# A change to a kernel

A Trainium2 kernel in raw Bass. Each change is traced through the code before it is run; then its result is given, and at the end why.

## The inputs

From the reference program:

~~~python
kernel_name = 'mk_adj_preln_d2_adj_512_1dd73d'
~~~

The reference program's inputs, by name, type and shape:

~~~text
x: float32 [128, 128, 512]
adj: float32 [128, 128, 128]
L0_gnn_W: float32 [8, 512, 64]
L0_gnn_b: float32 [8, 64]
L0_gnn_a_self: float32 [8, 64]
L0_gnn_a_neigh: float32 [8, 64]
L1_gnn_W1: float32 [1024, 512]
L1_gnn_b1: float32 [1024]
L1_gnn_gamma: float32 [1024]
L1_gnn_beta: float32 [1024]
L1_gnn_W2: float32 [512, 1024]
L1_gnn_b2: float32 [512]
~~~

## The kernel

This version passes the check below. Parts that the changes do not touch are left out, as marked.

~~~python
import concourse.bass as bass
from concourse import mybir
from contextlib import ExitStack
F32 = mybir.dt.float32
F32R = mybir.dt.float32r
ALU = mybir.AluOpType
ACT = mybir.ActivationFunctionType
X = mybir.AxisListType.X
P = 128
AHEAD = 5
UNROLL = 4
EPS = 1e-5
SLOPE = 0.2
ABSENT = -float(2 ** 36)
TINY = 1e-30
class Graph:
    def __init__(self, base, loop=None):
        self.base, self.loop = base, loop
    def plus(self, n):
        return Graph(self.base + n, self.loop)
    def within(self, total):
        return self.loop is not None or 0 <= self.base < total
    def slot(self, ring):
        return self.base % ring
    def has(self, back):
        return self.loop is not None or self.base >= back
    def count(self, back=0, per=1):
        n = (self.base + 1 - back) * per
        return n if self.loop is None else self.loop * (UNROLL * per) + n
    def uses(self, ring, per):
        n = (self.base // ring + 1) * per
        return n if self.loop is None else self.loop * (UNROLL // ring * per) + n
def turns(eng, turn, total, before={}):
    loops = (total - AHEAD - 3) // UNROLL
    for t in range(-AHEAD, 2):
        if t in before:
            before[t]()
        turn(Graph(t))
    with eng.Fori(0, loops) as k:
        for u in range(2, UNROLL + 2):
            turn(Graph(u, k))
    for t in range(2 + loops * UNROLL, total + 2):
        turn(Graph(t))
def gnn_two_layers(nc, x, xT, adj2, W0T, b0, a_self, a_neigh, W1T, b1, gammaT, betaT, W2T, b2, out):
    NG, N, D = x.shape
    HEADS = a_self.shape[0]
    UN = D // HEADS
    DH = W1T.shape[1]
    DC, HC = D // P, DH // P
    HALF = 512
    HH = HEADS // 2
    CB = HC // 2
    UE = UN + 1
    D2 = D // 2
    EW = 2 * HEADS
    SELF = HEADS + 2
    ROWS = HEADS + 1
    ctx = ExitStack()
    with ctx:
        def sb(name, shape, dt=F32):
            return ctx.enter_context(nc.sbuf_tensor(name, shape, dt))
        def sem(name):
            return ctx.enter_context(nc.semaphore(name))
        W0_hi, W0_lo = (sb(n, [P, DC, 2, D2 + EW], F32R) for n in ("W0_hi", "W0_lo"))
# ... lines 65 to 86 left out
        G = sb("G", [P, 4, N + 2])
# ... lines 88 to 108 left out
        att = sb("att", [P, HEADS, N])
        att_low = sb("att_low", [P, HEADS, N])
        neg_max = sb("neg_max", [P, HEADS])
        attT = sb("attT", [P, HEADS, N])
        rden = sb("rden", [P, HEADS])
        x1 = sb("x1", [P, 2, D])
# ... lines 115 to 124 left out
        def bank(name, n=1):
            return ctx.enter_context(nc.psum_tensor(name, [P, n * HALF], F32))
        p_w1a = bank("p_w1a")
# ... lines 128 to 136 left out
        s_in = [sem(f"s_in{i}") for i in range(4)]
        s_xT = [sem(f"s_xT{i}") for i in range(2)]
        s_out = [sem(f"s_out{i}") for i in range(2)]
        s_vectors, s_small = sem("s_vectors"), sem("s_small")
        s_raw = [sem(f"s_raw{i}") for i in range(5)]
        k_ones, k_ident = sem("k_ones"), sem("k_ident")
        k_prod_self, k_prod_neigh, k_pulled, k_wa_hi, k_wa_lo, k_e_pad = (sem("k_" + n) for n in ("prod_self", "prod_neigh", "pulled", "wa_hi", "wa_lo", "e_pad"))
        k_hi, k_lo0, k_lo1, k_lo2 = sem("k_hi"), sem("k_lo0"), sem("k_lo1"), sem("k_lo2")
        k_sums, k_sums_sb, k_mean, k_mean_sb, k_cent = sem("k_sums"), sem("k_sums_sb"), sem("k_mean"), sem("k_mean_sb"), sem("k_cent")
        s_stats0, s_mv0, s_ve0, s_rs0, s_xc = (sem("s_" + n) for n in ("stats0", "mv0", "ve0", "rs0", "xc"))
        s_h0_hi, s_h0_lo, s_feats, s_feats_sb = (sem("s_" + n) for n in ("h0_hi", "h0_lo", "feats", "feats_sb"))
        s_e_blk, s_es_low, s_eT, s_en_out, s_en_bc, s_u = (sem("s_" + n) for n in ("e_blk", "es_low", "eT", "en_out", "en_bc", "u"))
        s_mask, s_max, s_neg_s, s_neg_m, s_shifts, s_att = (sem("s_" + n) for n in ("mask", "max", "neg_s", "neg_m", "shifts", "att"))
# ... lines 150 to 156 left out
        en_rows = nc.dram_tensor("en_rows", [ROWS, N], F32, kind="Internal").ap()
        r_blocks = nc.dram_tensor("r_blocks", [P, DH], F32, kind="Internal").ap()
        block = ctx.enter_context(nc.Block())
        W0v, W1v, W2v = (w.rearrange("(c p) n -> p c n", p=P) for w in (W0T, W1T, W2T))
        PIECES = [
# ... lines 162 to 166 left out
        ]
        def piece(n):
            return raw[:, n % 4, :].rearrange("p (c n) -> p c n", c=4)
        def as_laid(n):
            return piece(n) if n else raw[:, 0, :].rearrange("p (c b n) -> p c b n", c=4, b=2)
        SMALL = 5
        a_bc = h
        wa_raw = x1[:, 0, 0:2 * DC * HEADS].rearrange("p (a c n) -> p a c n", a=2, c=DC)
        prod_self = att[:, :, :].rearrange("p h n -> p (h n)")
        prod_neigh = [attT[:, :, :].rearrange("p h n -> p (h n)")[:, 0:D], attT[:, :, :].rearrange("p h n -> p (h n)")[:, D:2 * D],
                      u[:, 1, 0:HH, :].rearrange("p h n -> p (h n)"), u[:, 1, HH:HEADS, :].rearrange("p h n -> p (h n)")]
        sums_sb, mean_sb = z, raw[:, 2, 0:D]
        @block.sync
        def _(sp):
            def nth(g):
                return g.base if g.loop is None else g.loop * UNROLL + g.base
            def load_x(g):
                sp.dma_start(x_in[:, g.slot(4), :], x[bass.ds(nth(g), 1), :, :].rearrange("a p d -> p (a d)")).then_inc(s_in[g.slot(4)], 16)
            def load_adj(g):
                if g.has(4):
                    sp.wait_ge(s_inc, g.count(4))
                    sp.wait_ge(s_mask, g.count(4))
                    sp.wait_ge(s_row, g.count(4))
                sp.dma_start(adj_in[:, g.slot(4), :, :], adj2[bass.ds(nth(g), 1), :, :, :].rearrange("a p t n -> p (a t) n")).then_inc(s_in[g.slot(4)], 16)
            def load(g):
                load_x(g)
                load_adj(g)
            def load_xT(g):
                if g.has(2):
                    sp.wait_ge(s_xc, g.count(2))
                sp.dma_start(xT_in[:, g.slot(2), :, :],
                             xT[bass.ds(nth(g), 1), :, :, :].rearrange("a p c n -> p (a c) n")).then_inc(s_xT[g.slot(2)], 16)
            def load_piece(n):
                if n == 4:
                    sp.wait_ge(k_prod_self, DC)
                    sp.wait_ge(k_prod_neigh, DC)
                    sp.wait_ge(k_lo0, 1)
                sp.dma_start(piece(n), PIECES[n][0]).then_inc(s_raw[n], 16)
            def bc(v, n):
                return v.rearrange("(a n) -> a n", a=1).broadcast_to([P, n])
            load(Graph(0))
            load_xT(Graph(0))
            load_piece(0)
            sp.dma_start(a_bc[:, 0, :], bc(a_self.rearrange("h u -> (h u)"), D)).then_inc(s_vectors, 16)
            sp.dma_start(a_bc[:, 1, :], bc(a_neigh.rearrange("h u -> (h u)"), D)).then_inc(s_vectors, 16)
            load(Graph(1))
            load_xT(Graph(1))
            def turn(t):
                g = t.plus(4)
                if g.within(NG) and (g.loop is not None or g.base >= 2):
                    load_xT(g)
                if t.plus(5).within(NG) and (t.loop is not None or t.base >= -1):
                    load_adj(t.plus(5))
                if g.within(NG + 2):
                    sp.wait_ge(s_eT, g.count())
                    for q in range(4):
                        sp.dma_start(en_rows[:, 32 * q:32 * (q + 1)], eT[32 * q:32 * q + ROWS, :]).then_inc(s_en_out, 16)
                    sp.wait_ge(s_en_out, g.count(per=64))
                    sp.dma_start(u[:, g.slot(2), :, :].rearrange("p h n -> p (h n)"),
                                 en_rows.rearrange("(a h) n -> a (h n)", a=1).broadcast_to([P, ROWS * N])).then_inc(s_en_bc, 16)
                g = t.plus(-2)
                if g.within(NG):
                    sp.wait_ge(s_y_sb, g.count())
                    sp.dma_start(out[bass.ds(nth(g), 1), :, :].rearrange("a p d -> p (a d)"), y[:, g.slot(2), :]).then_inc(s_out[g.slot(2)], 16)
                g = t
                if g.within(NG):
                    sp.wait_ge(s_rB, g.count())
                    sp.dma_start(r_blocks[:, :], rB).then_inc(s_rB_out, 16)
                    sp.wait_ge(s_rB_out, g.count(per=16))
                    for c in range(4):
                        sp.dma_start(rT[32 * c:32 * (c + 1), :].rearrange("a (k q b) -> a k q b", q=4, b=32),
                                     r_blocks.rearrange("(q a) (k c b) -> c a k q b", q=4, c=4, b=32)[c]).then_inc(s_rT, 16)
            def setup_rest():
                sp.dma_start(b0_bc[:, :], bc(b0.rearrange("h u -> (h u)"), D)).then_inc(s_small, 16)
                load(Graph(2))
                sp.dma_start(gamma_beta[:, 0, :], gammaT).then_inc(s_small, 16)
                sp.dma_start(gamma_beta[:, 1, :], betaT).then_inc(s_small, 16)
                load_piece(1)
                load_piece(2)
                load(Graph(3))
                sp.dma_start(b1_bc[:, :], bc(b1, DH)).then_inc(s_small, 16)
                sp.dma_start(b2_bc[:, :], bc(b2, D)).then_inc(s_small, 16)
                load_piece(3)
            def setup_last():
                load_piece(4)
            turns(sp, turn, NG, {-3: setup_rest, -2: setup_last})
            for i in range(2):
                sp.wait_ge(s_out[i], 16 * (NG // 2))
        @block.gpsimd
        def _(pool):
            nc.gpsimd.memset(ident[:, :], 0.0).then_inc(k_ones, 1)
            nc.gpsimd.memset(ones[:, :], 1.0).then_inc(k_ones, 1)
            nc.gpsimd.memset(halfpow[:, :], -0.5).then_inc(k_ones, 1)
            nc.gpsimd.memset(eps[:, :], EPS).then_inc(k_ones, 1)
            nc.gpsimd.memset(neg_one[:, :], -1.0).then_inc(k_ones, 1)
            nc.gpsimd.memset(absent[:, :], ABSENT).then_inc(k_ones, 1)
            nc.gpsimd.memset(G[:, 3, N:N + 2], 1.0).then_inc(k_ones, 1)
            nc.gpsimd.memset(feats[:, :, :, UN:UE], 1.0).then_inc(k_ones, 1)
            pool.wait_ge(k_ones, 8)
            nc.gpsimd.affine_select(out=ident[:, :], in_=ident[:, :], compare_op=ALU.not_equal, fill=1.0,
                                    base=0, pattern=[[-1, P]], channel_multiplier=1).then_inc(k_ident, 1)
            def split_rest(n, his, lo):
                pool.wait_ge(k_hi, his)
                nc.gpsimd.tensor_tensor(PIECES[n][2], as_laid(n), PIECES[n][1], ALU.subtract).then_inc(lo, 1)
            def setup_w0():
                pool.wait_ge(s_raw[0], 16)
                pool.wait_ge(s_vectors, 32)
                for c in range(DC):
                    nc.gpsimd.tensor_tensor(prod_neigh[c], piece(0)[:, c, :], a_bc[:, 1, :], ALU.mult).then_inc(k_prod_neigh, 1)
                split_rest(0, 1, k_lo0)
            def setup_w2():
                for n in (3, 4):
                    split_rest(n, n + 1, k_lo2)
            def rstd(g, mv, ve, rs, s_mv, s_ve, s_rs):
                pool.wait_ge(s_mv, g.count())
                nc.gpsimd.tensor_tensor(ve[:, :], mv[:, 1:2], eps[:, :], ALU.add).then_inc(s_ve, 1)
                pool.wait_ge(s_ve, g.count())
                nc.gpsimd.tensor_tensor(rs, ve[:, :], halfpow[:, :], ALU.pow).then_inc(s_rs, 1)
            def turn(t):
                g = t.plus(2)
                if g.within(NG):
                    pool.wait_ge(s_mask, g.count())
                    pool.wait_ge(s_en_bc, g.plus(2).count(per=16))
                    nc.gpsimd.tensor_tensor(u[:, g.slot(2), 0:HEADS, :], u[:, g.slot(2), 0:HEADS, :],
                                            mask[:, :].unsqueeze(1).broadcast_to([P, HEADS, N]), ALU.add).then_inc(s_u, 1)
                g = t.plus(4)
                if g.within(NG):
# ... lines 294 to 297 left out
                    nc.gpsimd.tensor_tensor(xc[:, :, :], xT_in[:, g.slot(2), :, :],
                                            u[:, g.slot(2), HEADS, :].unsqueeze(1).broadcast_to([P, DC, N]),
                                            ALU.subtract).then_inc(s_xc, 1)
                g = t
                if g.within(NG):
                    if g.has(2):
                        pool.wait_ge(s_z, g.count(2))
                    pool.wait_ge(s_ve2, g.count())
                    nc.gpsimd.tensor_tensor(rs2[:, g.slot(2):g.slot(2) + 1], ve2[:, :], halfpow[:, :], ALU.pow).then_inc(s_rs2, 1)
                    s, s4 = g.slot(2), g.slot(4)
                    if g.plus(2).within(NG):
                        pool.wait_ge(s_shifts, g.plus(2).count())
                    pool.wait_ge(s_hs, g.count())
                    pool.wait_ge(s_x1, g.count())
                    nc.gpsimd.tensor_tensor(rest[s4], x1[:, s, :], rest[s4], ALU.add).then_inc(s_xh, 1)
                    if g.base == 0:
                        pool.wait_ge(s_small, SMALL * 16)
                    pool.wait_ge(s_xh, g.count())
                    nc.gpsimd.tensor_tensor(rest[s4], rest[s4], b2_bc[:, :], ALU.add).then_inc(s_rest, 1)
                g = t.plus(1)
                if g.within(NG):
# ... lines 319 to 321 left out
                    pool.wait_ge(s_ve1, g.count())
                    nc.gpsimd.tensor_tensor(rs1[:, :], ve1[:, :], halfpow[:, :], ALU.pow).then_inc(s_rs1, 1)
                g = t.plus(2)
                if g.within(NG):
# ... lines 326 to 328 left out
                    nc.gpsimd.tensor_tensor(beT[:, 0:N], inc[:, g.slot(2), 1, :],
                                            inv[:, g.plus(-1).slot(4), 1:2].broadcast_to([P, N]), ALU.mult).then_inc(s_beT, 1)
                    nc.gpsimd.tensor_copy(beT[:, N:N + 1], adj_in[:, g.slot(4), 1, 0:1]).then_inc(s_row, 1)
                g = t.plus(-1)
                if g.within(NG):
# ... lines 334 to 336 left out
                    nc.gpsimd.tensor_tensor(G_lo[:, :], G[:, g.slot(4), 0:N], G_hi[:, :],
                                            ALU.subtract).then_inc(s_G_lo, 1)
                    pool.wait_ge(s_z_hi, g.count())
                    nc.gpsimd.tensor_tensor(z_lo[:, :], z[:, :], z_hi[:, :], ALU.subtract).then_inc(s_z_lo, 1)
                g = t.plus(5)
                if g.within(NG):
                    if g.has(1):
                        pool.wait_ge(s_rs0, g.count(1))
                    if g.has(4):
                        pool.wait_ge(s_feats_sb, g.count(4, per=2))
                        pool.wait_ge(s_es_low, g.count(4))
                    rstd(g, mv0, ve0, rs0[:, g.slot(4):g.slot(4) + 1], s_mv0, s_ve0, s_rs0)
            turns(pool, turn, NG, {-3: setup_w0, 0: setup_w2})
        @block.scalar
        def _(act):
            def rounded(n):
                act.wait_ge(s_raw[n], 16)
                if n >= 3:
                    act.wait_ge(k_cent, n - 2)
                nc.scalar.activation(PIECES[n][1], as_laid(n), ACT.Copy).then_inc(k_hi, 1)
            def copy_sums():
                act.wait_ge(k_sums, 1)
                nc.scalar.activation(sums_sb[0:2, :], p_w1a[0:2, :], ACT.Copy).then_inc(k_sums_sb, 1)
            def copy_means():
                act.wait_ge(k_mean, 2)
                act.wait_ge(k_lo1, 2)
                nc.scalar.activation(mean_sb, p_w1a[:, :], ACT.Copy, scale=1.0 / DH).then_inc(k_mean_sb, 1)
                nc.scalar.activation(t_bc[:, :], p_tb[:, :], ACT.Copy).then_inc(k_mean_sb, 1)
            rounded(0)
            def exps(g, half):
                act.wait_ge(s_shifts, g.count())
                if g.has(1):
                    act.wait_ge(s_attT, g.count(1))
                    act.wait_ge(s_att, g.count(1, per=2))
                for i in range(half * HH, (half + 1) * HH):
                    nc.scalar.activation(att[:, i, :], u[:, g.slot(2), i, :], ACT.Exp, bias=shifts[:, 0, i:i + 1])
                    last = nc.scalar.activation(att_low[:, i, :], u[:, g.slot(2), i, :], ACT.Exp, bias=shifts[:, 1, i:i + 1],
                                                scale=SLOPE)
                last.then_inc(s_exp, 1)
            def turn(t):
                if t.plus(1).within(NG):
                    exps(t.plus(1), 1)
# ... lines 379 to 453 left out
                if g.within(NG):
                    act.wait_ge(s_nm1, g.count())
                    if g.has(2):
                        act.wait_ge(s_hg, g.count(2))
                        act.wait_ge(s_xh, g.count(2))
                    nc.scalar.activation(h[:, g.slot(2), :], x1[:, g.slot(2), :], ACT.Relu, bias=nm1[:, :]).then_inc(s_h, 1)
                    if g.base == 0:
                        rounded(3)
# ... lines 462 to 485 left out
            def setup_w1a():
                rounded(1)
            def setup_w1b():
                rounded(2)
            def setup_w2b():
                rounded(4)
            turns(act, turn, NG, {-2: setup_w1a, -1: setup_w1b, 0: setup_w2b})
        @block.vector
        def _(dve):
            nc.vector.memset(e_blk[:, :], 0.0).then_inc(k_e_pad, 1)
            dve.wait_ge(k_e_pad, 1)
            def setup_wa():
                dve.wait_ge(s_raw[0], 16)
                dve.wait_ge(s_vectors, 32)
                for c in range(DC):
                    if c >= 2:
                        dve.wait_ge(k_pulled, c - 1)
                    nc.vector.tensor_tensor(prod_self[:, c % 2 * D:(c % 2 + 1) * D], piece(0)[:, c, :], a_bc[:, 0, :],
                                            ALU.mult).then_inc(k_prod_self, 1)
                    dve.wait_ge(k_prod_self, c + 1)
                    nc.vector.reduce_sum(wa_raw[:, 0, c, :], prod_self[:, c % 2 * D:(c % 2 + 1) * D].rearrange("p (h u) -> p h u", u=UN),
                                         X).then_inc(k_pulled, 1)
                for c in range(DC):
                    dve.wait_ge(k_prod_neigh, c + 1)
                    nc.vector.reduce_sum(wa_raw[:, 1, c, :], prod_neigh[c].rearrange("p (h u) -> p h u", u=UN),
                                         X).then_inc(k_pulled, 1)
                dve.wait_ge(k_pulled, 2 * DC)
                for a in range(2):
                    cols = slice(D2 + a * HEADS, D2 + (a + 1) * HEADS)
                    nc.vector.tensor_copy(W0_hi[:, :, 0, cols], wa_raw[:, 1 - a, :, :]).then_inc(k_wa_hi, 1)
                for a in range(2):
                    cols = slice(D2 + a * HEADS, D2 + (a + 1) * HEADS)
                    dve.wait_ge(k_wa_hi, a + 1)
                    nc.vector.tensor_tensor(W0_lo[:, :, 0, cols], wa_raw[:, 1 - a, :, :], W0_hi[:, :, 0, cols],
                                            ALU.subtract).then_inc(k_wa_lo, 1)
            def rest_of(n):
                dve.wait_ge(k_hi, n + 1)
                nc.vector.tensor_tensor(PIECES[n][2], piece(n), PIECES[n][1], ALU.subtract).then_inc(k_lo1, 1)
            def centre(m):
                for c in range(CB):
                    last = nc.vector.scalar_tensor_tensor(
                        piece(3 + m)[:, c, :], piece(3 + m)[:, c, :], gamma_beta[:, 0, m * CB + c:m * CB + c + 1],
                        mean_sb, ALU.mult, ALU.subtract)
                last.then_inc(k_cent, 1)
            def larger(g, half):
                dve.wait_ge(s_exp, g.count(per=2) - 1 + half)
                heads = slice(half * HH, (half + 1) * HH)
                nc.vector.tensor_tensor(att[:, heads, :], att[:, heads, :], att_low[:, heads, :], ALU.max).then_inc(s_att, 1)
            def feats_of(g, b, scale):
                nc.vector.scalar_tensor_tensor(feats[:, g.slot(2), b * HH:(b + 1) * HH, 0:UN],
                                               (p_fa, p_fb)[b][:, 0:D2].rearrange("p (h u) -> p h u", u=UN), scale,
                                               b0_bc[:, b * D2:(b + 1) * D2].rearrange("p (h u) -> p h u", u=UN),
                                               ALU.mult, ALU.add).then_inc(s_feats_sb, 1)
            def turn(t):
                g = t.plus(2)
                if g.within(NG):
# ... lines 542 to 549 left out
                    nc.vector.tensor_scalar(e_blk[:, 0:2 * SELF].rearrange("p (a n) -> p a n", a=2)[:, :, 0:HEADS],
                                            p_fa[:, D2:D2 + EW].rearrange("p (a h) -> p a h", a=2), scale, None,
                                            ALU.mult).then_inc(s_e_blk, 1)
                    nc.vector.tensor_scalar(e_blk[:, SELF + HEADS:SELF + EW], p_fa[:, D2 + HEADS:D2 + EW], scale, SLOPE,
                                            ALU.mult, ALU.mult).then_inc(s_es_low, 1)
                    if g.has(2):
                        dve.wait_ge(s_o, g.count(2))
# ... lines 557 to 601 left out
                if g.within(NG):
                    dve.wait_ge(s_inc, g.count())
                    nc.vector.reduce_sum(G[:, g.plus(-1).slot(4), N + 1:N + 2], inc[:, g.slot(2), 1, :], X).then_inc(s_sizes, 1)
                if g.within(NG + 1):
                    if g.within(NG):
# ... lines 607 to 613 left out
                if g.within(NG):
                    dve.wait_ge(s_w1, g.count(per=2))
                    nc.vector.scalar_tensor_tensor(r[:, HALF:DH], p_w1b[:, :], inv[:, g.slot(4), 0:1],
                                                   b1_bc[:, HALF:DH], ALU.mult, ALU.add).then_inc(s_pre, 1)
                g = t.plus(-2)
                if g.within(NG):
# ... lines 620 to 623 left out
                    nc.vector.scalar_tensor_tensor(y[:, g.slot(2), :], p_tb[:, :], inv[:, g.slot(4), 0:1],
                                                   rest[g.slot(4)], ALU.mult, ALU.add).then_inc(s_y_sb, 1)
                g = t
                if g.within(NG):
                    dve.wait_ge(s_r, g.count(per=2))
                    if g.has(1):
                        dve.wait_ge(s_rB_out, g.count(1, per=16))
                    if g.base == 0:
                        dve.wait_ge(k_lo2, 2)
                    nc.vector.transpose(rB, r[:, :]).then_inc(s_rB, 1)
                if t.base == -1:
                    rest_of(2)
                if t.base == -2:
                    rest_of(1)
                g = t.plus(2)
                if g.within(NG):
                    dve.wait_ge(s_u, g.count())
                    nc.vector.reduce_max(neg_max[:, :], u[:, g.slot(2), 0:HEADS, :], X, negate=True).then_inc(s_max, 1)
                    dve.wait_ge(s_max, g.count())
                    nc.vector.tensor_tensor(neg_s[:, :], neg_max[:, :], e_blk[:, SELF:SELF + HEADS], ALU.subtract).then_inc(s_neg_s, 1)
                    dve.wait_ge(s_neg_s, g.count())
                    nc.vector.scalar_tensor_tensor(neg_m[:, :], neg_s[:, :], SLOPE, neg_s[:, :], ALU.mult, ALU.min).then_inc(s_neg_m, 1)
                    dve.wait_ge(s_neg_m, g.count())
                    dve.wait_ge(s_es_low, g.count())
                    if g.has(1):
                        dve.wait_ge(s_exp, g.count(1, per=2))
                    nc.vector.tensor_tensor(shifts[:, :, :], e_blk[:, SELF:SELF + EW].rearrange("p (a h) -> p a h", a=2),
                                            neg_m[:, :].unsqueeze(1).broadcast_to([P, 2, HEADS]), ALU.add).then_inc(s_shifts, 1)
                g = t.plus(1)
                if g.within(NG):
                    s = g.slot(2)
                    dve.wait_ge(s_o, g.count())
                    nc.vector.reciprocal(rden[:, :].rearrange("p (b h) -> p b h", b=2), p_o[:, :, :, UN]).then_inc(s_rden, 1)
                    dve.wait_ge(s_rden, g.count())
                    nc.vector.tensor_tensor(o_sc.rearrange("p (b h u) -> p b h u", b=2, u=UN),
                                            p_o[:, :, :, 0:UN],
                                            rden[:, :].rearrange("p (b h) -> p b h", b=2).unsqueeze(3).broadcast_to([P, 2, HH, UN]),
                                            ALU.mult).then_inc(s_osc, 1)
                if g.within(NG):
                    dve.wait_ge(s_osc, g.count())
# ... lines 664 to 667 left out
                    dve.wait_ge(s_x1, g.count())
                    nc.vector.bn_stats(st1[:, :], x1[:, s, :]).then_inc(s_stats1, 1)
                g = t.plus(2)
                if g.within(NG + 1):
# ... lines 672 to 676 left out
                    nc.vector.scalar_tensor_tensor(inv[:, g.plus(-1).slot(4), :], G[:, g.plus(-1).slot(4), N:N + 2], 0.0, inv0[:, :],
                                                   ALU.is_gt, ALU.mult).then_inc(s_inv, 1)
                if t.plus(1).within(NG):
                    g = t.plus(1)
# ... lines 681 to 685 left out
                    nc.vector.tensor_scalar(ve1[:, :], mv1[:, 1:2], EPS, None, ALU.add).then_inc(s_ve1, 1)
                    nc.vector.tensor_scalar(nm1[:, :], mv1[:, 0:1], -1.0, None, ALU.mult).then_inc(s_nm1, 1)
                    dve.wait_ge(s_G_sb, g.count())
                    if g.has(1):
                        dve.wait_ge(s_hg, g.count(1))
                    dve.wait_ge(s_rs1, g.count())
                    nc.vector.tensor_scalar(G_rs[:, :], G[:, g.slot(4), 0:N], rs1[:, :], None, ALU.mult).then_inc(s_G_rs, 1)
                if t.base == -1:
                    dve.wait_ge(k_mean_sb, 2)
                    centre(0)
                    centre(1)
                if t.plus(2).within(NG):
                    larger(t.plus(2), 0)
                g = t.plus(-1)
                if g.within(NG):
                    dve.wait_ge(s_w2, g.count())
                    dve.wait_ge(s_rs2, g.count())
                    if g.has(1):
                        dve.wait_ge(s_z_lo, g.count(1))
                    nc.vector.scalar_tensor_tensor(z[:, :], p_w1a[:, :], rs2[:, g.slot(2):g.slot(2) + 1], t_bc[:, :],
                                                   ALU.mult, ALU.add).then_inc(s_z, 1)
                g = t.plus(5)
                if g.within(NG):
# ... lines 709 to 713 left out
                        dve.wait_ge(s_eT, g.count(1))
                if t.plus(1).within(NG):
                    dve.wait_ge(s_hg_hi, t.plus(1).count())
                    nc.vector.tensor_tensor(hg_lo[:, :], p_w1b[:, :], hg_hi[:, :], ALU.subtract).then_inc(s_hg_lo, 1)
                if g.within(NG):
                    nc.vector.bn_aggr(mv0, st0[:, :]).then_inc(s_mv0, 1)
            turns(dve, turn, NG, {-3: setup_wa})
        @block.tensor
        def _(pe):
            mm = nc.tensor.matmul
            pe.wait_ge(k_ident, 1)
            def sums():
                pe.wait_ge(s_raw[3], 16)
                pe.wait_ge(s_raw[4], 16)
                pe.wait_ge(s_small, SMALL * 16)
                for c in range(HC):
                    last = mm(p_w1a[0:2, :], gamma_beta[:, :, c],
                              piece(3 + c // CB)[:, c % CB, :], start=c == 0, stop=c == HC - 1)
                last.then_inc(k_sums, 1)
            def spread():
                pe.wait_ge(k_sums_sb, 1)
                for row, dst in ((0, p_w1a), (1, p_tb)):
                    mm(dst[:, :], ident[0:2, row:row + 1].broadcast_to([2, P]), sums_sb[0:2, :],
                       start=True, stop=True).then_inc(k_mean, 1)
            def three(dst, hi, lo, w_hi, w_lo, first, final):
                mm(dst, hi, w_hi, start=first, stop=False)
                mm(dst, hi, w_lo, start=False, stop=False)
                return mm(dst, lo, w_hi, start=False, stop=final)
            def high(dst, hi, w_hi, w_lo, first):
                mm(dst, hi, w_hi, start=first, stop=False)
                mm(dst, hi, w_lo, start=False, stop=False)
            def low(dst, lo, w_hi, final):
                return mm(dst, lo, w_hi, start=False, stop=final)
            def part(c):
                return slice(c * P, (c + 1) * P)
            def hidden(g, half, dst):
                n = slice(half * HALF, (half + 1) * HALF)
                for c in range(DC):
                    high(dst[:, :], hg_hi[:, part(c)], W1_hi[:, c, n], W1_lo[:, c, n], c == 0)
                pe.wait_ge(s_hg_lo, g.count())
                for c in range(DC):
                    last = low(dst[:, :], hg_lo[:, part(c)], W1_hi[:, c, n], c == DC - 1)
                last.then_inc(s_w1, 1)
            def features(c, b):
                dst, n = ((p_fa, D2 + EW), (p_fb, D2))[b]
                return three(dst[:, 0:n], h0[:, c, 0, :], h0[:, c, 1, :], W0_hi[:, c, b, 0:n], W0_lo[:, c, b, 0:n], c == 0, c == DC - 1)
            def transposes(dst, src, s):
                for c in range(HALF // P):
                    last = nc.tensor.transpose(dst[:, c * P:(c + 1) * P], src[:, c * P:(c + 1) * P], ident[:, :])
                last.then_inc(s, 1)
            def turn(t):
                g = t
# ... lines 766 to 772 left out
                if g.within(NG):
# ... lines 774 to 777 left out
                    three(p_tb[:, :], G_hi[:, :], G_lo[:, :], z_hi[:, :], z_lo[:, :],
                          True, True).then_inc(s_y, 1)
                g = t.plus(1)
                if g.within(NG):
# ... lines 782 to 784 left out
                    for i in range(HEADS):
                        last = nc.tensor.transpose(p_att[:, i * N:(i + 1) * N], att[:, i, :], ident[:, :])
                    last.then_inc(s_attT, 1)
                g = t.plus(3)
                if g.within(NG):
                    pe.wait_ge(s_h0_lo, g.count())
                    if g.base == 0:
                        pe.wait_ge(k_lo0, 1)
                        pe.wait_ge(k_wa_lo, 2)
                    if g.has(1):
                        pe.wait_ge(s_feats_sb, g.count(1, per=2))
                    for c in range(2):
                        features(c, 0)
                        features(c, 1)
                g = t.plus(1)
                if g.within(NG):
                    pe.wait_ge(s_attT_sb, g.count())
                    pe.wait_ge(s_feats_sb, g.count(per=2))
                    for i in range(HEADS):
                        last = mm(p_o[:, i // HH, i % HH, :], attT[:, i, :], feats[:, g.slot(2), i, :], start=True, stop=True)
                    last.then_inc(s_o, 1)
                if t.base == -1:
                    pe.wait_ge(s_G_sb, 1)
                    spread()
                g = t.plus(-1)
                if g.within(NG):
# ... lines 811 to 813 left out
                    for c in range(HC):
                        if g.base == 0 and c % CB == 0:
                            pe.wait_ge(k_lo2, 1 + c // CB)
                        high(p_w1a[:, :], rT_hi[:, part(c)], W2_hi[:, c, :], W2_lo[:, c, :], c == 0)
                    pe.wait_ge(s_rT_lo, g.count())
                    for c in range(HC):
                        last = low(p_w1a[:, :], rT_lo[:, part(c)], W2_hi[:, c, :], c == HC - 1)
                    last.then_inc(s_w2, 1)
                g = t.plus(3)
                if g.within(NG):
                    features(2, 0)
                g = t.plus(1)
                if g.within(NG):
# ... lines 827 to 830 left out
                    for c in range(DC):
                        last = mm(p_w1b[:, c * P:(c + 1) * P], h[:, g.slot(2), c * P:(c + 1) * P], G_rs[:, :],
                                  start=True, stop=True)
                    last.then_inc(s_hg, 1)
                g = t.plus(3)
                if g.within(NG):
# ... lines 837 to 840 left out
                if g.within(NG):
# ... lines 842 to 847 left out
                    if g.has(4):
                        pe.wait_ge(s_y_sb, g.count(4))
                    mm(p_G, inc[:, g.slot(2), 1, :], beT[:, :], start=True, stop=True).then_inc(s_G, 1)
            def setup_w1():
                pe.wait_ge(k_lo1, 2)
                pe.wait_ge(k_mean_sb, 2)
            turns(pe, turn, NG, {-1: sums, 0: setup_w1})
_INS = ["x", "xT", "adj2", "W0T", "b0", "a_self", "a_neigh", "W1T", "b1", "gammaT", "betaT", "W2T", "b2"]
def kernel(x, adj, L0_gnn_W, L0_gnn_b, L0_gnn_a_self, L0_gnn_a_neigh, L1_gnn_W1, L1_gnn_b1, L1_gnn_gamma,
           L1_gnn_beta, L1_gnn_W2, L1_gnn_b2):
    import numpy as np
    import concourse.bacc as bacc
    from concourse.bass_utils import run_bass_kernel_spmd
    adj = np.asarray(adj)
    f = np.asarray(L0_gnn_W).shape[1]
    laid = {
        "x": x,
        "xT": np.asarray(x).transpose(0, 2, 1).reshape(len(x), -1, P, np.asarray(x).shape[1]).transpose(0, 2, 1, 3),
        "adj2": np.stack([adj, adj.transpose(0, 2, 1)], axis=2),
        "W0T": np.asarray(L0_gnn_W).transpose(1, 0, 2).reshape(f, -1),
        "b0": L0_gnn_b, "a_self": L0_gnn_a_self, "a_neigh": L0_gnn_a_neigh,
        "W1T": np.asarray(L1_gnn_W1).T, "b1": L1_gnn_b1,
        "gammaT": np.asarray(L1_gnn_gamma).reshape(-1, P).T, "betaT": np.asarray(L1_gnn_beta).reshape(-1, P).T,
        "W2T": np.asarray(L1_gnn_W2).T, "b2": L1_gnn_b2,
    }
    nc = bacc.Bacc("TRN2", target_bir_lowering=False, num_devices=1)
    arrays, args = {}, []
    for name in _INS:
        a = np.ascontiguousarray(laid[name])
        arrays[f"in_{name}"] = a
        args.append(nc.dram_tensor(f"in_{name}", a.shape, mybir.dt.from_np(a.dtype), kind="ExternalInput").ap())
    out = nc.dram_tensor("out", arrays["in_x"].shape, F32, kind="ExternalOutput").ap()
    gnn_two_layers(nc, *args, out)
    got = run_bass_kernel_spmd(nc, [arrays], core_ids=[0])
    return got.results[0]["out"]
~~~

## The check

Each version is built for the chip and then run in the instruction-level simulator with its race detector on. The run must end, and the outputs must be finite and agree with the reference within bounds. A version can fail by a data race, a semaphore race, a deadlock, NaN or inf, wrong values, a read of memory that it has not written, or a refusal by the build. The simulator fills memory that was never written with NaN and refuses most reads of bytes that still belong to an earlier tile. The race detector takes semaphore waits and drains, with what follows from them, as order. Queue order serves between TensorE's matmuls and transposes, except in the row-tile case below; on another engine it does not order a compute instruction's write after an earlier compute instruction's read, whatever the distance. It also counts as data races, when nothing orders them, two engines on one PSUM bank and 32-partition quadrant, reads included; two matmuls from different row tiles of one tiling mode into one bank and quadrant; and two Pool instructions in which different Q7 cores both read or both write the same 16 partitions, the cores being counted from each operand's start partition. A wait on an engine's compute instruction covers its earlier compute instructions. Most reads of SBUF or PSUM bytes last written under another tensor's name are refused, padding included.

## Change 1, to the kernel above

~~~diff
--- before.py
+++ after.py
@@ -41,9 +41,9 @@
             turn(Graph(u, k))
     for t in range(2 + loops * UNROLL, total + 2):
         turn(Graph(t))
-def gnn_two_layers(nc, x, xT, adj2, W0T, b0, a_self, a_neigh, W1T, b1, gammaT, betaT, W2T, b2, out):
+def gnn_two_layers(nc, x, xT, adj2, W0T, W0U, b0, a_diag, W1T, b1, gammaT, betaT, W2T, b2, out):
     NG, N, D = x.shape
-    HEADS = a_self.shape[0]
+    HEADS = b0.shape[0]
     UN = D // HEADS
     DH = W1T.shape[1]
     DC, HC = D // P, DH // P
@@ -140,7 +140,8 @@
         s_vectors, s_small = sem("s_vectors"), sem("s_small")
         s_raw = [sem(f"s_raw{i}") for i in range(5)]
         k_ones, k_ident = sem("k_ones"), sem("k_ident")
-        k_prod_self, k_prod_neigh, k_pulled, k_wa_hi, k_wa_lo, k_e_pad = (sem("k_" + n) for n in ("prod_self", "prod_neigh", "pulled", "wa_hi", "wa_lo", "e_pad"))
+        s_w0u = sem("s_w0u")
+        k_wa, k_wa_hi, k_wa_lo, k_e_pad = (sem("k_" + n) for n in ("wa", "wa_hi", "wa_lo", "e_pad"))
         k_hi, k_lo0, k_lo1, k_lo2 = sem("k_hi"), sem("k_lo0"), sem("k_lo1"), sem("k_lo2")
         k_sums, k_sums_sb, k_mean, k_mean_sb, k_cent = sem("k_sums"), sem("k_sums_sb"), sem("k_mean"), sem("k_mean_sb"), sem("k_cent")
         s_stats0, s_mv0, s_ve0, s_rs0, s_xc = (sem("s_" + n) for n in ("stats0", "mv0", "ve0", "rs0", "xc"))
@@ -170,11 +171,9 @@
         def as_laid(n):
             return piece(n) if n else raw[:, 0, :].rearrange("p (c b n) -> p c b n", c=4, b=2)
         SMALL = 5
-        a_bc = h
-        wa_raw = x1[:, 0, 0:2 * DC * HEADS].rearrange("p (a c n) -> p a c n", a=2, c=DC)
-        prod_self = att[:, :, :].rearrange("p h n -> p (h n)")
-        prod_neigh = [attT[:, :, :].rearrange("p h n -> p (h n)")[:, 0:D], attT[:, :, :].rearrange("p h n -> p (h n)")[:, D:2 * D],
-                      u[:, 1, 0:HH, :].rearrange("p h n -> p (h n)"), u[:, 1, HH:HEADS, :].rearrange("p h n -> p (h n)")]
+        w0u = [att[:, :, :].rearrange("p (c k) n -> p c (k n)", c=2), att_low[:, :, :].rearrange("p (c k) n -> p c (k n)", c=2)]
+        a_sb = sb("a_sb", [P, DC, 2, 2])
+        wa_ps = p_w1a[:, 0:DC * EW].rearrange("p (c n) -> p c n", c=DC)
         sums_sb, mean_sb = z, raw[:, 2, 0:D]
         @block.sync
         def _(sp):
@@ -196,21 +195,16 @@
                     sp.wait_ge(s_xc, g.count(2))
                 sp.dma_start(xT_in[:, g.slot(2), :, :],
                              xT[bass.ds(nth(g), 1), :, :, :].rearrange("a p c n -> p (a c) n")).then_inc(s_xT[g.slot(2)], 16)
-            def load_piece(n):
-                if n == 4:
-                    sp.wait_ge(k_prod_self, DC)
-                    sp.wait_ge(k_prod_neigh, DC)
-                    sp.wait_ge(k_lo0, 1)
-                sp.dma_start(piece(n), PIECES[n][0]).then_inc(s_raw[n], 16)
+            def load_last_piece():
+                sp.wait_ge(k_hi, 1)
+                sp.wait_ge(k_lo0, 1)
+                sp.dma_start(piece(4), PIECES[4][0]).then_inc(s_raw[4], 16)
             def bc(v, n):
                 return v.rearrange("(a n) -> a n", a=1).broadcast_to([P, n])
             load(Graph(0))
             load_xT(Graph(0))
-            load_piece(0)
-            sp.dma_start(a_bc[:, 0, :], bc(a_self.rearrange("h u -> (h u)"), D)).then_inc(s_vectors, 16)
-            sp.dma_start(a_bc[:, 1, :], bc(a_neigh.rearrange("h u -> (h u)"), D)).then_inc(s_vectors, 16)
+            sp.dma_start(a_sb[:, :, :, :], a_diag).then_inc(s_vectors, 16)
             load(Graph(1))
-            load_xT(Graph(1))
             def turn(t):
                 g = t.plus(4)
                 if g.within(NG) and (g.loop is not None or g.base >= 2):
@@ -237,19 +231,16 @@
                         sp.dma_start(rT[32 * c:32 * (c + 1), :].rearrange("a (k q b) -> a k q b", q=4, b=32),
                                      r_blocks.rearrange("(q a) (k c b) -> c a k q b", q=4, c=4, b=32)[c]).then_inc(s_rT, 16)
             def setup_rest():
+                load_xT(Graph(1))
                 sp.dma_start(b0_bc[:, :], bc(b0.rearrange("h u -> (h u)"), D)).then_inc(s_small, 16)
-                load(Graph(2))
                 sp.dma_start(gamma_beta[:, 0, :], gammaT).then_inc(s_small, 16)
                 sp.dma_start(gamma_beta[:, 1, :], betaT).then_inc(s_small, 16)
-                load_piece(1)
-                load_piece(2)
+                load(Graph(2))
                 load(Graph(3))
                 sp.dma_start(b1_bc[:, :], bc(b1, DH)).then_inc(s_small, 16)
                 sp.dma_start(b2_bc[:, :], bc(b2, D)).then_inc(s_small, 16)
-                load_piece(3)
-            def setup_last():
-                load_piece(4)
-            turns(sp, turn, NG, {-3: setup_rest, -2: setup_last})
+                load_last_piece()
+            turns(sp, turn, NG, {-3: setup_rest})
             for i in range(2):
                 sp.wait_ge(s_out[i], 16 * (NG // 2))
         @block.gpsimd
@@ -265,18 +256,6 @@
             pool.wait_ge(k_ones, 8)
             nc.gpsimd.affine_select(out=ident[:, :], in_=ident[:, :], compare_op=ALU.not_equal, fill=1.0,
                                     base=0, pattern=[[-1, P]], channel_multiplier=1).then_inc(k_ident, 1)
-            def split_rest(n, his, lo):
-                pool.wait_ge(k_hi, his)
-                nc.gpsimd.tensor_tensor(PIECES[n][2], as_laid(n), PIECES[n][1], ALU.subtract).then_inc(lo, 1)
-            def setup_w0():
-                pool.wait_ge(s_raw[0], 16)
-                pool.wait_ge(s_vectors, 32)
-                for c in range(DC):
-                    nc.gpsimd.tensor_tensor(prod_neigh[c], piece(0)[:, c, :], a_bc[:, 1, :], ALU.mult).then_inc(k_prod_neigh, 1)
-                split_rest(0, 1, k_lo0)
-            def setup_w2():
-                for n in (3, 4):
-                    split_rest(n, n + 1, k_lo2)
             def rstd(g, mv, ve, rs, s_mv, s_ve, s_rs):
                 pool.wait_ge(s_mv, g.count())
                 nc.gpsimd.tensor_tensor(ve[:, :], mv[:, 1:2], eps[:, :], ALU.add).then_inc(s_ve, 1)
@@ -346,7 +325,7 @@
                         pool.wait_ge(s_feats_sb, g.count(4, per=2))
                         pool.wait_ge(s_es_low, g.count(4))
                     rstd(g, mv0, ve0, rs0[:, g.slot(4):g.slot(4) + 1], s_mv0, s_ve0, s_rs0)
-            turns(pool, turn, NG, {-3: setup_w0, 0: setup_w2})
+            turns(pool, turn, NG)
         @block.scalar
         def _(act):
             def rounded(n):
@@ -362,6 +341,12 @@
                 act.wait_ge(k_lo1, 2)
                 nc.scalar.activation(mean_sb, p_w1a[:, :], ACT.Copy, scale=1.0 / DH).then_inc(k_mean_sb, 1)
                 nc.scalar.activation(t_bc[:, :], p_tb[:, :], ACT.Copy).then_inc(k_mean_sb, 1)
+            act.dma_start(piece(0), PIECES[0][0]).then_inc(s_raw[0], 16)
+            W0Uv = W0U.rearrange("(b c p) n -> b p c n", b=2, p=P)
+            for b in range(2):
+                act.dma_start(w0u[b], W0Uv[b]).then_inc(s_w0u, 16)
+            for n in range(1, 4):
+                act.dma_start(piece(n), PIECES[n][0]).then_inc(s_raw[n], 16)
             rounded(0)
             def exps(g, half):
                 act.wait_ge(s_shifts, g.count())
@@ -494,33 +479,15 @@
         def _(dve):
             nc.vector.memset(e_blk[:, :], 0.0).then_inc(k_e_pad, 1)
             dve.wait_ge(k_e_pad, 1)
-            def setup_wa():
-                dve.wait_ge(s_raw[0], 16)
-                dve.wait_ge(s_vectors, 32)
-                for c in range(DC):
-                    if c >= 2:
-                        dve.wait_ge(k_pulled, c - 1)
-                    nc.vector.tensor_tensor(prod_self[:, c % 2 * D:(c % 2 + 1) * D], piece(0)[:, c, :], a_bc[:, 0, :],
-                                            ALU.mult).then_inc(k_prod_self, 1)
-                    dve.wait_ge(k_prod_self, c + 1)
-                    nc.vector.reduce_sum(wa_raw[:, 0, c, :], prod_self[:, c % 2 * D:(c % 2 + 1) * D].rearrange("p (h u) -> p h u", u=UN),
-                                         X).then_inc(k_pulled, 1)
-                for c in range(DC):
-                    dve.wait_ge(k_prod_neigh, c + 1)
-                    nc.vector.reduce_sum(wa_raw[:, 1, c, :], prod_neigh[c].rearrange("p (h u) -> p h u", u=UN),
-                                         X).then_inc(k_pulled, 1)
-                dve.wait_ge(k_pulled, 2 * DC)
-                for a in range(2):
-                    cols = slice(D2 + a * HEADS, D2 + (a + 1) * HEADS)
-                    nc.vector.tensor_copy(W0_hi[:, :, 0, cols], wa_raw[:, 1 - a, :, :]).then_inc(k_wa_hi, 1)
-                for a in range(2):
-                    cols = slice(D2 + a * HEADS, D2 + (a + 1) * HEADS)
-                    dve.wait_ge(k_wa_hi, a + 1)
-                    nc.vector.tensor_tensor(W0_lo[:, :, 0, cols], wa_raw[:, 1 - a, :, :], W0_hi[:, :, 0, cols],
-                                            ALU.subtract).then_inc(k_wa_lo, 1)
-            def rest_of(n):
+            def rest_of(n, lo):
                 dve.wait_ge(k_hi, n + 1)
-                nc.vector.tensor_tensor(PIECES[n][2], piece(n), PIECES[n][1], ALU.subtract).then_inc(k_lo1, 1)
+                nc.vector.tensor_tensor(PIECES[n][2], as_laid(n), PIECES[n][1], ALU.subtract).then_inc(lo, 1)
+            def setup_w0():
+                rest_of(0, k_lo0)
+                dve.wait_ge(k_wa, 1)
+                nc.vector.tensor_copy(W0_hi[:, :, 0, D2:D2 + EW], wa_ps).then_inc(k_wa_hi, 1)
+                dve.wait_ge(k_wa_hi, 1)
+                nc.vector.tensor_tensor(W0_lo[:, :, 0, D2:D2 + EW], wa_ps, W0_hi[:, :, 0, D2:D2 + EW], ALU.subtract).then_inc(k_wa_lo, 1)
             def centre(m):
                 for c in range(CB):
                     last = nc.vector.scalar_tensor_tensor(
@@ -632,9 +599,9 @@
                         dve.wait_ge(k_lo2, 2)
                     nc.vector.transpose(rB, r[:, :]).then_inc(s_rB, 1)
                 if t.base == -1:
-                    rest_of(2)
+                    rest_of(2, k_lo1)
                 if t.base == -2:
-                    rest_of(1)
+                    rest_of(1, k_lo1)
                 g = t.plus(2)
                 if g.within(NG):
                     dve.wait_ge(s_u, g.count())
@@ -696,6 +663,9 @@
                     centre(1)
                 if t.plus(2).within(NG):
                     larger(t.plus(2), 0)
+                if t.base == 0:
+                    rest_of(3, k_lo2)
+                    rest_of(4, k_lo2)
                 g = t.plus(-1)
                 if g.within(NG):
                     dve.wait_ge(s_w2, g.count())
@@ -717,10 +687,17 @@
                     nc.vector.tensor_tensor(hg_lo[:, :], p_w1b[:, :], hg_hi[:, :], ALU.subtract).then_inc(s_hg_lo, 1)
                 if g.within(NG):
                     nc.vector.bn_aggr(mv0, st0[:, :]).then_inc(s_mv0, 1)
-            turns(dve, turn, NG, {-3: setup_wa})
+            turns(dve, turn, NG, {-3: setup_w0})
         @block.tensor
         def _(pe):
             mm = nc.tensor.matmul
+            pe.wait_ge(s_vectors, 16)
+            pe.wait_ge(s_w0u, 32)
+            for f in range(DC):
+                for c in range(DC):
+                    last = mm(wa_ps[:, f, :].rearrange("p (a h) -> p a h", a=2)[:, :, 2 * c:2 * c + 2],
+                              w0u[c // 2][:, c % 2, f * P:(f + 1) * P], a_sb[:, c, :, :], start=True, stop=True)
+            last.then_inc(k_wa, 1)
             pe.wait_ge(k_ident, 1)
             def sums():
                 pe.wait_ge(s_raw[3], 16)
@@ -790,7 +767,7 @@
                     pe.wait_ge(s_h0_lo, g.count())
                     if g.base == 0:
                         pe.wait_ge(k_lo0, 1)
-                        pe.wait_ge(k_wa_lo, 2)
+                        pe.wait_ge(k_wa_lo, 1)
                     if g.has(1):
                         pe.wait_ge(s_feats_sb, g.count(1, per=2))
                     for c in range(2):
@@ -852,20 +829,25 @@
                 pe.wait_ge(k_lo1, 2)
                 pe.wait_ge(k_mean_sb, 2)
             turns(pe, turn, NG, {-1: sums, 0: setup_w1})
-_INS = ["x", "xT", "adj2", "W0T", "b0", "a_self", "a_neigh", "W1T", "b1", "gammaT", "betaT", "W2T", "b2"]
+_INS = ["x", "xT", "adj2", "W0T", "W0U", "b0", "a_diag", "W1T", "b1", "gammaT", "betaT", "W2T", "b2"]
 def kernel(x, adj, L0_gnn_W, L0_gnn_b, L0_gnn_a_self, L0_gnn_a_neigh, L1_gnn_W1, L1_gnn_b1, L1_gnn_gamma,
            L1_gnn_beta, L1_gnn_W2, L1_gnn_b2):
     import numpy as np
     import concourse.bacc as bacc
     from concourse.bass_utils import run_bass_kernel_spmd
     adj = np.asarray(adj)
-    f = np.asarray(L0_gnn_W).shape[1]
+    heads, f, units = np.asarray(L0_gnn_W).shape
+    a_diag = np.zeros((2, units, heads // 2, 2, 2), np.float32)
+    for k, a in enumerate((L0_gnn_a_neigh, L0_gnn_a_self)):
+        for p in range(2):
+            a_diag[p, :, :, k, p] = np.asarray(a)[p::2, :].T
     laid = {
         "x": x,
         "xT": np.asarray(x).transpose(0, 2, 1).reshape(len(x), -1, P, np.asarray(x).shape[1]).transpose(0, 2, 1, 3),
         "adj2": np.stack([adj, adj.transpose(0, 2, 1)], axis=2),
         "W0T": np.asarray(L0_gnn_W).transpose(1, 0, 2).reshape(f, -1),
-        "b0": L0_gnn_b, "a_self": L0_gnn_a_self, "a_neigh": L0_gnn_a_neigh,
+        "W0U": np.asarray(L0_gnn_W).transpose(0, 2, 1).reshape(-1, f),
+        "b0": L0_gnn_b, "a_diag": a_diag.reshape(2 * units, heads // 2, 2, 2),
         "W1T": np.asarray(L1_gnn_W1).T, "b1": L1_gnn_b1,
         "gammaT": np.asarray(L1_gnn_gamma).reshape(-1, P).T, "betaT": np.asarray(L1_gnn_beta).reshape(-1, P).T,
         "W2T": np.asarray(L1_gnn_W2).T, "b2": L1_gnn_b2,
~~~

### Trace

1. Hunks in the diff's order.
   - Signature and `HEADS = b0.shape[0]`: `a_self` and `a_neigh` give way to `W0U` and `a_diag`.
   - Semaphores: `s_w0u` and `k_wa` are new; `k_prod_self`, `k_prod_neigh` and `k_pulled` go.
   - Scratch: `w0u` views `att` and `att_low`; `a_sb` is a new tensor of 64 bytes a partition; `wa_ps` views `p_w1a`.
   - SP: `load_last_piece` replaces `load_piece`, `load_xT(Graph(1))` moves into `setup_rest`, and loads are reordered.
   - Pool: `split_rest`, `setup_w0` and `setup_w2` go.
   - ACT: issues the DMAs of pieces 0 to 3 and of `w0u`.
   - DVE: `rest_of(n, lo)`, a new `setup_w0`, and `rest_of(3, k_lo2)`, `rest_of(4, k_lo2)` in turn 0.
   - PE: 16 matmuls into `wa_ps` at the start; the wait on `k_wa_lo` becomes 1.
   - Host: builds `W0U` and `a_diag`.

2. Host layout: do the products come out as before? `L0_gnn_W` is (heads, f, units), so `W0U` row is h*64+u for 8 heads of 64 units (D = 512). `"(b c p) n -> b p c n"` gives pair 2b+c and partition (h%2)*64+u. `a_diag[p, :, :, k, p]` puts `a[2c+p, u]` at row p*64+u, pair c, column (k, p), zero elsewhere. The matmul output at columns `2 * c:2 * c + 2` of plane k is therefore head 2c+p's sum over u. Plane 0 is neighbour and plane 1 is self. The old code copied `wa_raw[:, 1 - a]` with row 1 neighbour, so the order agrees.

3. Shapes and operands of the 16 matmuls. lhsT is `w0u[c // 2][:, c % 2, f * P:(f + 1) * P]`, [128, 128]; rhs is `a_sb[:, c, :, :]`, [128, 2, 2]; the output is [128, 2, 2]. All are fp32, and 64 columns fit bank `p_w1a`. Every one has `start=True`. The Trainium skill's PSUM page says that such a start clears the bank's bits and leaves the data, and none of these accumulates on an earlier one. The values stay.

4. Who fills `w0u` and `a_sb` before PE reads them? ACT issues two DMAs of +16 on `s_w0u`, and PE has `pe.wait_ge(s_w0u, 32)`, the full count of both. `a_sb` has one DMA and `pe.wait_ge(s_vectors, 16)`. Both are closed.

5. Can `exps` overwrite `att` while PE reads `w0u`? ACT waits on `s_shifts`, incremented by DVE after `dve.wait_ge(k_wa, 1)` in `setup_w0`, and `k_wa` is on the last matmul. That order holds.

6. Bank `p_w1a`: DVE reads `wa_ps` after `k_wa`, with one PSUM input per instruction and [128, 4, 16] on each side. The next printed PE write is `sums`, before turn -1. PE's turn -3 holds `pe.wait_ge(k_wa_lo, 1)` for graph 0, which covers the copy and the subtraction. Left-out PE lines in turns -5 to -3 are not judged.

7. Slot 0 of `raw`: piece 4 lands where piece 0 was. `load_last_piece` waits for `k_hi` 1 (ACT's rounding) and `k_lo0` 1 (DVE's subtraction). Both readers are covered. Can that SP wait block? `rest_of(0, k_lo0)` needs only `k_hi` 1, from `rounded(0)` after `s_raw[0]`, whose DMA ACT issues itself. DVE reaches it before its turn -3. SP moves on.

8. The moved `load_xT(Graph(1))` comes before SP's turn -3, ahead of `load_xT(Graph(2))` in turn -2. Its slot 1 has no earlier use. It is in order.

9. The removed Pool blocks leave waits behind. Increments of `k_lo2` used to come from Pool's `split_rest(3, ...)` and `split_rest(4, ...)`. Printed waits on it are `pe.wait_ge(k_lo2, 1 + c // CB)` for graph 0 in turn 1, and `dve.wait_ge(k_lo2, 2)`. Is the second now met by DVE's own instructions, and on which side of them does it stand?

10. DVE's turn 0, in printed order. After the `g = t.plus(-2)` block comes `g = t`, and `g.within(NG)` is true for base 0. It waits on `s_r` at 2; `g.has(1)` is false; then `if g.base == 0:` is true and `dve.wait_ge(k_lo2, 2)` is issued. `nc.vector.transpose(rB, r[:, :])` follows. The diff shows that wait as context, unchanged.

11. Further down in the same turn come the `s_max`, `s_o` and `s_inv` blocks, then `larger(t.plus(2), 0)`, then `if t.base == 0:` with `rest_of(3, k_lo2)` and `rest_of(4, k_lo2)`. These are the only increments of `k_lo2` in the new version, both on DVE and both behind the wait. When DVE reaches the wait, `k_lo2` is 0.

12. Could they have run earlier? `turn(Graph(0))` is called once, and earlier turns -5 to -1 have `t.base` other than 0, calling only `rest_of(1, k_lo1)` and `rest_of(2, k_lo1)`. The loop starts at base 2. No left-out line needs to supply the increment: `k_lo2` was formerly raised only by the two removed Pool calls, each by 1, and the diff adds no others. The engine's stream runs in order, so it stops at 0 against 2.

13. Does DVE get that far? `s_r` for graph 0 depends on ACT and PE turns -1 and 0, partly left out. Earlier setup steps are `centre(0)` and `centre(1)` in DVE turn -1, which wait on `k_mean_sb` 2, fed by `sums`, `copy_sums`, `spread` and `copy_means`. Piece 4's load was cleared in step 7, so that chain is fed. If anything left out blocked earlier, the result would still be a stop.

14. Weighing. The layout, PSUM view, scratch reuse and DMA waits all close on printed lines. The moved split does not: DVE waits for `k_lo2` 2 ahead of its own two increments, on every schedule. No printed line shows an earlier race. The forecast is a deadlock in DVE's turn 0, with PE then stuck on `k_lo2` and SP on `s_rB`.

Verdict before the run: it deadlocks (chance of passing: 2 in 100).

### Result

The version deadlocked.

~~~text
DeadlockException: Deadlock detected!
simulate(): machine quiescent with 10 timeline(s) still parked — deadlock:
  Core 0: DVE waits for an instruction of its own.
  The program has branches, so an instruction said to be still to come may never run.
  Core 0: DVE is stuck at I-2032 (StreamTranspose, kernel.py:600): k_lo2 (Sem125) is 0 and must be >= 2. DVE I-2067 (TensorTensor, kernel.py:484) would add 1, but comes 19 instructions after this wait, on the same engine; 1 more instruction would add to it.
  Core 0: PL is stuck at I-506 (TensorTensor, kernel.py:285): s_ve2 (Sem187) is 0 and must be >= 1. ACT I-1027 (Activation, kernel.py:425) would add 1, but comes 2 instructions after I-1024, where ACT is stuck; 11 more instructions would add to it.
  Core 0: SP is stuck at I-121 (DMACopy, kernel.py:228): s_rB (Sem189) is 0 and must be >= 1. DVE I-2032 (StreamTranspose, kernel.py:600) would add 1, but DVE is stuck at it; 11 more instructions would add to it.
  Core 0: PE is stuck at I-3267 (EventSemaphore, just before kernel.py:809): s_h (Sem174) is 1 and must be >= 2. ACT I-1045 (Activation, kernel.py:444) would add 1, but comes 15 instructions after I-1024, where ACT is stuck; 10 more instructions would add to it.
~~~

## Trying a fix

Steps 9 to 12 found it: DVE is stuck at I-2032 with `k_lo2` 0 of 2, and I-2067, 19 instructions later, is its own. Both splits must precede the wait, which stays because it orders their finish before the write of `rB`.

~~~diff
--- before.py
+++ after.py
@@ -597,4 +597,6 @@
                         dve.wait_ge(s_rB_out, g.count(1, per=16))
                     if g.base == 0:
+                        rest_of(3, k_lo2)
+                        rest_of(4, k_lo2)
                         dve.wait_ge(k_lo2, 2)
                     nc.vector.transpose(rB, r[:, :]).then_inc(s_rB, 1)
@@ -664,7 +666,4 @@
                 if t.plus(2).within(NG):
                     larger(t.plus(2), 0)
-                if t.base == 0:
-                    rest_of(3, k_lo2)
-                    rest_of(4, k_lo2)
                 g = t.plus(-1)
                 if g.within(NG):
~~~

Both increments now precede the wait, so it reaches 2. The splits need `k_hi` 4 and 5 at the point where the old DVE wait already needed them through Pool, so no new cycle should arise. `centre` ran in turn -1, and PE reads the low parts in turn 1. The remaining risk is a race in left-out lines that the deadlock hid, such as an early PE write to `p_w1a` or an alias of `raw`. Chance of passing: 85 in 100.

The patched version passed the check.

The run confirms that DVE passes its wait and that no race was hidden behind it in the simulator; the patched version was not run on a chip. The patch cures the fault and keeps the rest of the change. It gives up only the later place of the two splits: graph 0's transpose into `rB` now follows them on DVE. The printed code shows no other wait of this kind to mend. The definition of `rB` is left out, so whether it shares bytes with what the splits use, and so whether the transpose still needs the kept wait, rests on lines not printed.

## Why change 1 failed

The deciding rule follows from the code and the message: an engine's stream cannot pass its own wait to reach the increment that the wait needs. Before the change the same wait was safe because another engine, Pool, raised `k_lo2` in `setup_w2`. A chip run would likely hang too (not run): the Trainium skill's page on debugging hangs names unsatisfiable semaphore waits as a cause.

The trace in hindsight. The forecast of a deadlock in DVE's turn 0 was right, and steps 9 to 12 decided it.

Step 14 is false in "with PE then stuck on `k_lo2`": PE stopped at `s_h`, 1 against 2, behind ACT. Its wait on `k_lo2` belongs to turn 1, and it had not reached that wait. The half on SP and `s_rB` was right.

Steps 6 and 13 rested partly on left-out lines. The message settles 13: DVE did reach the wait. The doubts of steps 2 to 8 on the layout, `w0u`, `wa_ps` and the slots of `raw` are settled for the simulator by the patched version, which differs from the failing one only in the moved calls.

To carry over. When work that raises a semaphore moves from another engine onto the engine that waits on it, check that the new increments stand before that wait in the engine's own stream.
